# A change to a kernel

A Trainium2 kernel in raw Bass for eight cores. Each change is traced through the code before it is run; then its result is given, and at the end why.

## The inputs

From the reference program:

~~~python
kernel_name = 'mk_xattn_seq_d4_seqx_r4_e0c585'
~~~

The reference program's inputs, by name, type and shape, before any split over the cores:

~~~text
x: float32 [8, 256, 256]
ctx_1024: float32 [8, 256, 256]
mask_Bx1x1xS2_if1: int32 [8, 1, 1, 256]
mask_Bx1xSxS2_if1: int32 [8, 1, 256, 256]
L0_xattn_sa_wq: float32 [256, 256]
L0_xattn_sa_bq: float32 [256]
L0_xattn_sa_wk: float32 [256, 256]
L0_xattn_sa_bk: float32 [256]
L0_xattn_sa_wv: float32 [256, 256]
L0_xattn_sa_bv: float32 [256]
L0_xattn_sa_wo: float32 [256, 256]
L0_xattn_sa_bo: float32 [256]
L0_xattn_ca_wq: float32 [256, 256]
L0_xattn_ca_bq: float32 [256]
L0_xattn_ca_wk: float32 [256, 256]
L0_xattn_ca_bk: float32 [256]
L0_xattn_ca_wv: float32 [256, 256]
L0_xattn_ca_bv: float32 [256]
L0_xattn_ca_wo: float32 [256, 256]
L0_xattn_ca_bo: float32 [256]
L0_xattn_ffn_w1: float32 [1024, 256]
L0_xattn_ffn_b1: float32 [1024]
L0_xattn_ffn_w2: float32 [256, 1024]
L0_xattn_ffn_b2: float32 [256]
L0_xattn_ln1_g: float32 [256]
L0_xattn_ln1_b: float32 [256]
L0_xattn_ln2_g: float32 [256]
L0_xattn_ln2_b: float32 [256]
L0_xattn_ln3_g: float32 [256]
L0_xattn_ln3_b: float32 [256]
L1_xattn_e_wq: float32 [256, 256]
L1_xattn_e_wk: float32 [256, 256]
L1_xattn_e_wv: float32 [256, 256]
L1_xattn_e_wm: float32 [256, 256]
L1_xattn_e_w1: float32 [256, 512]
L1_xattn_e_w2: float32 [512, 256]
L1_xattn_e_g1: float32 [256]
L1_xattn_e_b1: float32 [256]
L1_xattn_e_g2: float32 [256]
L1_xattn_e_b2: float32 [256]
L1_xattn_d_wq0: float32 [256, 256]
L1_xattn_d_wk0: float32 [256, 256]
L1_xattn_d_wv0: float32 [256, 256]
L1_xattn_d_wm0: float32 [256, 256]
L1_xattn_d_wq1: float32 [256, 256]
L1_xattn_d_wk1: float32 [256, 256]
L1_xattn_d_wv1: float32 [256, 256]
L1_xattn_d_wm1: float32 [256, 256]
L1_xattn_d_w1: float32 [256, 512]
L1_xattn_d_w2: float32 [512, 256]
L1_xattn_d_g0: float32 [256]
L1_xattn_d_b0: float32 [256]
L1_xattn_d_g1: float32 [256]
L1_xattn_d_b1: float32 [256]
L1_xattn_d_g2: float32 [256]
L1_xattn_d_b2: float32 [256]
L2_xattn_sa_ln_g: float32 [256]
L2_xattn_sa_ln_b: float32 [256]
L2_xattn_sa_in_w: float32 [768, 256]
L2_xattn_sa_in_b: float32 [768]
L2_xattn_sa_out_w: float32 [256, 256]
L2_xattn_sa_out_b: float32 [256]
L2_xattn_ca_q_ln_g: float32 [256]
L2_xattn_ca_q_ln_b: float32 [256]
L2_xattn_ca_kv_ln_g: float32 [256]
L2_xattn_ca_kv_ln_b: float32 [256]
L2_xattn_ca_in_w: float32 [768, 256]
L2_xattn_ca_in_b: float32 [768]
L2_xattn_ca_out_w: float32 [256, 256]
L2_xattn_ca_out_b: float32 [256]
L2_xattn_moe_ln_g: float32 [256]
L2_xattn_moe_ln_b: float32 [256]
L2_xattn_router_w: float32 [8, 256]
L2_xattn_router_b: float32 [8]
L2_xattn_e_fc1_w: float32 [8, 1024, 256]
L2_xattn_e_fc1_b: float32 [8, 1024]
L2_xattn_e_fc2_w: float32 [8, 256, 1024]
L2_xattn_e_fc2_b: float32 [8, 256]
L3_xattn_mmha_wq: float32 [256, 256]
L3_xattn_mmha_wq_b: float32 [256]
L3_xattn_mmha_wk: float32 [256, 256]
L3_xattn_mmha_wk_b: float32 [256]
L3_xattn_mmha_wv: float32 [256, 256]
L3_xattn_mmha_wv_b: float32 [256]
L3_xattn_mmha_wo: float32 [256, 256]
L3_xattn_mmha_wo_b: float32 [256]
L3_xattn_mha_wq: float32 [256, 256]
L3_xattn_mha_wq_b: float32 [256]
L3_xattn_mha_wk: float32 [256, 256]
L3_xattn_mha_wk_b: float32 [256]
L3_xattn_mha_wv: float32 [256, 256]
L3_xattn_mha_wv_b: float32 [256]
L3_xattn_mha_wo: float32 [256, 256]
L3_xattn_mha_wo_b: float32 [256]
L3_xattn_ln1_g: float32 [256]
L3_xattn_ln1_b: float32 [256]
L3_xattn_ln2_g: float32 [256]
L3_xattn_ln2_b: float32 [256]
L3_xattn_ln3_g: float32 [256]
L3_xattn_ln3_b: float32 [256]
L3_xattn_ffn_w1: float32 [256, 1024]
L3_xattn_ffn_b1: float32 [1024]
L3_xattn_ffn_w2: float32 [1024, 256]
L3_xattn_ffn_b2: float32 [256]
~~~

## The kernel

This version passes the check below. Parts that the changes do not touch are left out, as marked.

~~~python
from contextlib import ExitStack
import numpy as np
import concourse.bass as bass
from concourse import mybir
F32 = mybir.dt.float32
F32R = mybir.dt.float32r
BF16 = mybir.dt.bfloat16
I32 = mybir.dt.int32
U32 = mybir.dt.uint32
ALU = mybir.AluOpType
ACT = mybir.ActivationFunctionType
AX = mybir.AxisListType
P = 128
B = 8
S = 256
D = 256
NT = S // P
NF = D // P
H = 16
DH = D // H
G = P // (2 * DH)
# ... lines 22 to 24 left out
SCALE = DH ** -0.5
# ... lines 26 to 29 left out
FIRST, SECOND, GUARD, MASK_ROW, THIRD = 0, DH, 2 * DH, 2 * DH + 2, 3 * DH
# ... lines 31 to 36 left out
UNITS = ["L0s", "L0c", "L0f1", "L0f2", "L1e", "L1ef", "L1s", "L1c", "L1df", "L2s", "L2c"] + \
        [f"E{e}{m}" for e in range(NE) for m in "12"] + ["L3s", "L3c", "L3f1", "L3f2"]
# ... lines 39 to 43 left out
ROWS = {"L0s": ["L0_xattn_sa_bv", "L0_xattn_sa_bo", "L0_xattn_ln1_g", "L0_xattn_ln1_b"],
        "L0c": ["L0_xattn_ca_bv", "L0_xattn_ca_bo", "L0_xattn_ln2_g", "L0_xattn_ln2_b"],
        "L0f": ["L0_xattn_ffn_b2", "L0_xattn_ln3_g", "L0_xattn_ln3_b"],
        "L1e": ["L1_xattn_e_g1", "L1_xattn_e_b1"], "L1ef": ["L1_xattn_e_g2", "L1_xattn_e_b2"],
        "L1s": ["L1_xattn_d_g0", "L1_xattn_d_b0"], "L1c": ["L1_xattn_d_g1", "L1_xattn_d_b1"],
        "L1df": ["L1_xattn_d_g2", "L1_xattn_d_b2"],
        "L2s": ["@L2_xattn_sa_in_b:2", "L2_xattn_sa_out_b"],
        "L2c": ["@L2_xattn_ca_in_b:2", "L2_xattn_ca_out_b"],
        "L3s": ["L3_xattn_mmha_wv_b", "L3_xattn_mmha_wo_b"],
        "L3c": ["L3_xattn_mha_wv_b", "L3_xattn_mha_wo_b"],
        "L3f": ["L3_xattn_ffn_b2"]}
RLAYERS = list(ROWS)
ROFF = {n: sum(len(ROWS[m]) for m in RLAYERS[:i]) for i, n in enumerate(RLAYERS)}
MAXROWS = 4
ROW_SLOTS = 3
COLS = ["L0_xattn_sa_bq", "L0_xattn_sa_bk", "L0_xattn_ca_bq", "L0_xattn_ca_bk",
        "@L2_xattn_sa_in_b:0", "@L2_xattn_sa_in_b:1", "@L2_xattn_ca_in_b:0", "@L2_xattn_ca_in_b:1",
        "L3_xattn_mmha_wq_b", "L3_xattn_mmha_wk_b", "L3_xattn_mha_wq_b", "L3_xattn_mha_wk_b",
        "L2_xattn_sa_ln_g", "L2_xattn_sa_ln_b", "L2_xattn_ca_q_ln_g", "L2_xattn_ca_q_ln_b",
        "L2_xattn_ca_kv_ln_g", "L2_xattn_ca_kv_ln_b", "L2_xattn_moe_ln_g", "L2_xattn_moe_ln_b",
        "L3_xattn_ln1_g", "L3_xattn_ln1_b", "L3_xattn_ln2_g", "L3_xattn_ln2_b",
        "L3_xattn_ln3_g", "L3_xattn_ln3_b"]
COFF = {}
_o = 0
for _n, _k in [(n, NF) for n in COLS] + [("L0_xattn_ffn_b1", 8), ("L3_xattn_ffn_b1", 8),
                                         ("experts", NE * FE // P), ("router_w", NF * NE), ("router_b", NE),
                                         ("iota", NE), ("key_ones", 1), ("query_ones", 1), ("even", 1), ("odd", 1), ("heads", 2 * 2 * G), ("ident", P),
                                         ("blocks", LB)]:
    COFF[_n] = _o
# ... lines 73 to 91 stand in the diff
class Mark:
    def __init__(self, sem, base):
        self.sem, self.base = sem, base
    def at(self, k):
        return self.sem, self.base + k
class Core:
    def __init__(self, nc, ctx, d):
        self.nc, self.ctx, self.d = nc, ctx, d
        sb = lambda n, s, t=F32: ctx.enter_context(nc.sbuf_tensor(n, s, t))
        def two_kinds(n, s):
            with nc.sbuf_tensor(n, s, F32) as plain:
                pass
            return plain, sb(n + "_r", s, F32R)
        self.sems, self.counts = {}, {}
        self.X = sb("X", [P, NT, D])
        self.C = sb("C", [P, NT, D])
        self.xn = sb("xn", [P, NT, D])
        self.ctx_in = sb("ctx_in", [P, NT, D])
        self.xb = sb("xb", [P, NT, D])
        self.y = sb("y", [P, NT, D])
        self.z = sb("z", [P, NT, D])
        self.xT = sb("xT", [P, NF, S])
        self.ctxT = sb("ctxT", [P, NF, S])
        self.ctxnT = sb("ctxnT", [P, NF, S])
        self.cT = sb("cT", [P, NF, S])
        self.ring, self.ring_lo = zip(*[two_kinds(f"w{i}", [P, UNIT]) for i in range(RING)])
        self.hi = [sb(f"w_hi{i}", [P, UNIT], F32R) for i in range(HI_SLOTS)]
        self.rows = [sb(f"rows{i}", [P, MAXROWS, D]) for i in range(ROW_SLOTS)]
        self.cols = sb("cols", [P, NCOLS])
        self.sel = sb("sel", [P, 4, G, P], F32R)
        self.ident = self.cols[:, COFF["ident"]:COFF["ident"] + P]
        self.ident_heads = self.ident.rearrange("p (g i x) -> p g i x", g=G, i=2)
        self.ident_bf = sb("ident_bf", [P, P], BF16)
        self.eps = sb("eps", [P, 1])
        self.exps, self.big = two_kinds("exps_sb", [P, 4 * UNIT])
        tile = lambda i: self.big[:, i * UNIT:(i + 1) * UNIT]
        self.qx = tile(0).rearrange("p (f g s) -> p f g s", f=NF, g=G)
        self.kx = tile(1).rearrange("p (f g s) -> p f g s", f=NF, g=G)
        self.e = [self.exps[:, (2 + i) * UNIT:(3 + i) * UNIT].rearrange("p (k g s) -> p k g s", k=NT, g=G) for i in range(2)]
        self.tile = lambda i: tile(i).rearrange("p (f s) -> p f s", s=S)
        self.hid_hi = [self.tile(i) for i in range(2)]
        self.hid_lo = [self.tile(2 + i) for i in range(2)]
        self.hid_l0 = self.exps[:, 2 * UNIT:3 * UNIT].rearrange("p (f s) -> p f s", s=S)
        self.hid = sb("hid", [P, FE // P, S])
        self.qh = sb("qh", [P, NF, S], F32R)
        self.ql = sb("ql", [P, NF, S], F32R)
        self.kh = sb("kh", [P, NF, S], F32R)
        self.kl = sb("kl", [P, NF, S], F32R)
        self.xh, self.xl = self.qh, self.ql
        self.vx = sb("vx", [P, NT, NF * G, 2, 2 * DH])
        self.pv_sb = sb("pv_sb", [P, NF, 2, S])
        self.picked = sb("picked", [P, NF, S])
        self.picked_odd = sb("picked_odd", [P, S])
        self.neg = [sb(f"neg{i}", [P, NT, G]) for i in range(2)]
        self.negb = [sb(f"negb{i}", [P, NT, G, 3], BF16) for i in range(2)]
        self.rcp = sb("rcp", [P, NF, S])
        self.rcp_sums = sb("rcp_sums", [P, NF, NT, 2 * G])
        self.on = sb("on", [P, NF, S])
        self.mask_q = sb("mask_q", [P, NT, S], BF16)
        self.mask_k = sb("mask_k", [P, NT, S], BF16)
        self.causal_q = sb("causal_q", [P, P], BF16)
        self.causal_k = sb("causal_k", [P, P], BF16)
        self.key_bias = sb("key_bias", [P, NT])
        self.key_row = sb("key_row", [1, S + P], F32R)
        self.stats = sb("stats", [P, NT, 6])
        self.mv = sb("mv", [P, NT, 2])
        self.lnv = sb("lnv", [P, NT])
        self.rstd = sb("rstd", [P, NT])
        self.ctx_stats = sb("ctx_stats", [P, NT, 6])
        self.ctx_mv = sb("ctx_mv", [P, NT, 2])
        self.ctx_lnv = sb("ctx_lnv", [P, NT])
        self.ctx_rstd = sb("ctx_rstd", [P, NT])
        self.psum = ctx.enter_context(nc.psum_tensor("psum", [P, 8, 512], F32))
        self.unit_in = [self.mark(f"unit_in{i}", 0) for i in range(RING)]
        self.unit_done = {}
    def mark(self, name, k):
        if name not in self.sems:
            self.sems[name] = self.ctx.enter_context(self.nc.semaphore(name))
            self.counts[name] = 0
        m = Mark(self.sems[name], self.counts[name])
        self.counts[name] += k
        return m
    def keep_warm(self, pe, n, bank):
        for _ in range(n):
            pe.matmul(self.psum[:, bank, :], self.ident_bf[:, :], self.mask_k[:, :, :].rearrange("p t s -> p (t s)"),
# ... lines 177 to 182 stand in the diff
        return self.psum[:, i, 0:S]
    def col(self, name, j=0):
        c = COFF[name] + j
        return self.cols[:, c:c + 1]
    def unit(self, name):
        return self.ring[UINDEX[name] % RING]
    def unit_ready(self, name):
        i = UINDEX[name]
        return self.unit_in[i % RING].sem, 16 * (i // RING + 1)
    def row(self, layer, j):
        return self.rows[RLAYERS.index(layer) % ROW_SLOTS][:, j, :]
    def rows_ready(self, layer):
        i = RLAYERS.index(layer)
        return self.mark(f"rows_in{i % ROW_SLOTS}", 0).sem, 16 * (i // ROW_SLOTS + 1)
class Turn:
    BANKS = 0, 2
    def __init__(self, c, src, ready, out, ln=None, by_tile=True, takes=1):
        self.c, self.src, self.ready, self.out, self.ln = c, src, ready, out, ln
        self.behind = [NT - 1 - t if by_tile else 0 for t in range(NT)]
        self.turned = c.mark("turned", NF)
        self.taken_a = c.mark("turn_taken_act", takes)
        self.taken_v = c.mark("turn_taken_dve", takes)
    def tensor(self, pe):
# ... lines 206 to 209 left out
        for t in range(NT):
            pe.wait_ge(ready, last - self.behind[t])
            for f in range(NF):
                m = pe.transpose(c.psum[:, self.BANKS[f], t * P:(t + 1) * P], self.src[:, t, f * P:(f + 1) * P], c.ident)
                if t == NT - 1:
                    m.then_inc(self.turned.sem, 1)
    def scalar(self, a):
        c = self.c
        a.wait_ge(*self.turned.at(1))
        if self.ln:
            i = a.activation(self.out[:, 0, :], c.half(self.BANKS[0]), ACT.Identity, bias=c.col(self.ln[1], 0), scale=c.col(self.ln[0], 0))
        else:
            i = a.activation(self.out[:, 0, :], c.half(self.BANKS[0]), ACT.Copy)
        i.then_inc(self.taken_a.sem, 1)
    def vector(self, v):
        c = self.c
        v.wait_ge(*self.turned.at(2))
        if self.ln:
            i = v.tensor_scalar(self.out[:, 1, :], c.half(self.BANKS[1]), c.col(self.ln[0], 1), c.col(self.ln[1], 1), ALU.mult, ALU.add)
        else:
            i = v.tensor_copy(self.out[:, 1, :], c.half(self.BANKS[1]))
# ... lines 231 to 234 left out
class SplitTurn(Turn):
# ... lines 236 to 239 left out
    def scalar(self, a):
        c = self.c
        if self.ln:
            a.wait_ge(*self.turned.at(1))
            gain = dict(bias=c.col(self.ln[1], 0), scale=c.col(self.ln[0], 0))
            a.activation(c.xh[:, 0, :], c.half(self.BANKS[0]), ACT.Identity, **gain).then_inc(self.hi_a.sem, 1)
            a.activation(self.out[:, 0, :], c.half(self.BANKS[0]), ACT.Identity, **gain).then_inc(self.taken_a.sem, 1)
            return
        for f in range(NF):
            a.wait_ge(*self.turned.at(f + 1))
            a.activation(c.xh[:, f, :], c.half(self.BANKS[f]), ACT.Copy).then_inc(self.hi_a.sem, 1)
    def vector(self, v):
        c = self.c
        if self.ln:
            v.wait_ge(*self.turned.at(NF))
            for out, mark in ((c.xh, self.hi_v), (self.out, self.taken_v)):
                v.tensor_scalar(out[:, 1, :], c.half(self.BANKS[1]), c.col(self.ln[0], 1), c.col(self.ln[1], 1),
                                ALU.mult, ALU.add).then_inc(mark.sem, 1)
        for f in range(NF):
# ... lines 259 to 262 left out
            v.tensor_tensor(c.xl[:, f, :], self.out[:, f, :] if self.ln else c.half(self.BANKS[f]),
# ... lines 264 to 310 left out
class Finish:
# ... lines 312 to 321 left out
    def gpsimd(self, pool):
# ... lines 323 to 327 left out
        pool.tensor_tensor(c.xb[:, :, :], self.state[:, :, :],
                           c.row(self.layer, row).unsqueeze(1).broadcast_to([P, NT, D]), ALU.add
# ... lines 330 to 373 left out
class Attention:
    Q_BANK, K_BANK = (3, 0), (4, 5)
    SEL_K, SEL_Q = ((6, 7), (4, 5)), ((2, 3), (6, 7))
    ROW_BANKS, GUARD_BANK, COLUMN_BANK, PV_BANK = (0, 1, 2), 3, 4, 6
# ... lines 378 to 381 left out
    def __init__(self, c, name, state_ready, bq, bk, kind, g, mask=None, ln=None, kvT=None, kv_ready=None, by_tile=True):
        self.c, self.name, self.bq, self.bk, self.mask = c, name, bq, bk, mask
        self.cross = kvT is not None
        self.V_BANK = 1 if self.cross else self.PV_BANK + 1
        self.norm = Norm(c, c.X, state_ready) if ln else None
        self.turn = Turn(c, c.xn if ln else c.X, self.norm.ready if ln else state_ready, c.xT, ln, by_tile)
        self.kvT, self.kv_ready = kvT if self.cross else c.xT, kv_ready
# ... lines 389 to 394 left out
        self.kx_a, self.kx_v = mk("kx_act", NF), mk("kx_dve", 0 if self.cross else 1)
        self.vx = mk("values", 2)
        self.scores, self.maxed = mk("scores", self.UNITS * n), mk("maxed", self.UNITS * n)
        self.neg_hi, self.neg_lo = mk("neg_hi", n), mk("neg_lo", n)
        self.neg_rows, self.guards = mk("neg_rows", n), mk("guards", n)
# ... lines 400 to 411 left out
        self.next = None
        self.ahead = []
        self.masks = {"self": (c.mask_q, c.mask_k), "causal": (c.causal_q, c.causal_k)}.get(mask)
    def queries_of(self, k):
        return slice(k * P if self.mask == "causal" else 0, S)
    def step(self, engine):
        if self.fill:
            next(self.fill[engine])
# ... lines 420 to 428 left out
    def stack(self, pe, banks, which, hi, lo, f, mask=None):
# ... lines 430 to 444 left out
    def scores_of(self, pe, out, lhs, rhs, mask, tile, seen):
        for x in range(2):
            m = pe.matmul(out[:, x, seen], lhs(x), rhs(x)[:, seen], start=x == 0, stop=mask is None, skip_group_check=True)
        if mask is not None:
            part = mask[:, tile, :] if self.mask == "self" else mask[:, :]
            at = slice(0, S) if self.mask == "self" else slice(tile * P, (tile + 1) * P)
            m = pe.matmul(out[:, :, at], self.c.ident_bf[:, :], part.unsqueeze(1).broadcast_to([P, 2, at.stop - at.start]),
                          start=False, stop=True, skip_group_check=True)
        return m
    def score_rows(self, pe, b, t, j):
# ... lines 455 to 460 left out
        elif n == 0:
            pe.wait_ge(*self.q_lo.at(NF))
            if self.cross:
                pe.wait_ge(*self.vx.at(2))
        if i == 0 and t == 0 and j == 0:
            pe.wait_ge(*self.qx_a.at(f + 1))
            pe.wait_ge(*self.kx_a.at(f + 1))
            if f == 0:
                pe.wait_ge(*self.qx_v.at(1))
                pe.wait_ge(*self.kx_v.at(0 if self.cross else 1))
# ... lines 471 to 476 left out
    def guard_rows(self, pe, b):
        c = self.c
        r = HALF * (b % 2) + GUARD
        pe.wait_ge(*self.guards.at(b))
        pe.wait_ge(*self.neg_lo.at(b + 1))
        for g in range(G):
            for t in range(NT):
                m = pe.transpose(self.guard_psum(b)[:, g, t * P:(t + 1) * P], c.negb[b % 2][:, t, g, :], c.ident_bf[:, :],
                                 tile_position=(0, r))
        m.then_inc(self.neg_rows.sem, 1)
    def guard_psum(self, b):
        r = HALF * (b % 2) + GUARD
        return self.c.psum[r:r + 3, self.GUARD_BANK, :].bitcast(BF16).rearrange("p (g s) -> p g s", s=S)
    def score_columns(self, pe, b, k):
# ... lines 491 to 494 left out
        if k == 0:
            pe.wait_ge(*self.guards.at(b + 1))
        for j in range(self.HALVES):
# ... lines 498 to 502 left out
            c.keep_warm(pe, WARM[self.name]["columns"], self.COLUMN_BANK + j)
            self.scores_of(pe, c.bank(self.COLUMN_BANK + j), lambda x: c.kx[h, f, 2 * j + x, k * P:(k + 1) * P],
                           lambda x: c.qx[h, f, 2 * j + x, :], mask, k, self.queries_of(k)).then_inc(self.keyed.sem, 1)
    def values(self, pe, b, k):
# ... lines 507 to 510 left out
        if b == 0 and not self.cross:
            pe.wait_ge(*self.vx.at(2))
# ... lines 513 to 515 left out
        for g in range(G):
            q = self.queries_of(k)
            m = pe.matmul(self.pv_psum(b, 2 * DH * g)[:, q], c.vx[:, k, f * G + g, i, :],
                          c.e[b % 2][:, k, g, q], start=k == 0, stop=k == NT - 1, tile_position=(0, 2 * DH * g),
# ... lines 520 to 522 left out
    def pv_psum(self, b, row=None):
        rows = slice(0, P) if row is None else slice(row, row + 2 * DH)
# ... lines 525 to 528 left out
    def sums(self, pe, f, i):
# ... lines 530 to 544 left out
    def product(self, pe, f):
# ... lines 546 to 550 left out
            m = pe.matmul(c.half(2 * t), c.on[:, f, t * P:(t + 1) * P], w[:, a:a + D], start=f == 0, stop=f == NF - 1,
                          skip_group_check=True)
            if f == NF - 1:
                m.then_inc(self.fin.out_psum.sem, 1)
    def sums_at(self, f):
        return self.c.psum[:, self.PV_BANK + f, 0:NT * 2 * G].rearrange("p (t h) -> p t h", t=NT)
    def spread_reciprocals(self, pe, f):
        c = self.c
        pe.wait_ge(*self.rcp_spread.at(f + 1))
        for t in range(NT):
            m = pe.matmul(c.psum[:, self.PV_BANK + f, S + t * P:S + (t + 1) * P],
                          c.rcp[:, f, t * P:(t + 1) * P], c.ident, start=True, stop=True)
        m.then_inc(self.rcp_psum.sem, 1)
    def context_keys(self, pe, f):
        pe.wait_ge(*self.c.unit_ready(self.name))
        pe.wait_ge(*self.kv_ready)
        self.k_proj(pe, f)
    def tensor(self, pe):
        c = self.c
        if self.cross:
            self.context_keys(pe, 1)
            self.v_proj(pe)
            self.stack_k(pe, 0)
        c.keep_warm(pe, WARM[self.name]["front"], self.GUARD_BANK)
# ... lines 575 to 580 stand in the diff
            self.q_proj(pe, f)
            if not self.cross:
                self.k_proj(pe, f)
        if self.start:
# ... lines 585 to 593 stand in the diff
        for n in range(len(self.ROW_BANKS)):
            self.score_rows(pe, 0, *divmod(n, self.HALVES))
        if not self.cross:
            self.stack_k(pe, 1)
        pe.wait_ge(*self.kx_a.at(1))
        pe.wait_ge(*self.kx_v.at(0 if self.cross else 1))
        if self.cross:
            self.stack_q(pe, 1)
        self.score_rows(pe, 0, 1, 1)
        if not self.cross:
            self.stack_q(pe, 1)
        self.score_rows(pe, 1, 0, 0)
        pe.wait_ge(*self.kx_a.at(NF))
        c.keep_warm(pe, WARM[self.name]["guards"], 5)
        self.guard_rows(pe, 0)
        self.score_rows(pe, 1, 0, 1)
        c.keep_warm(pe, WARM[self.name]["rows2"], 5)
        self.score_rows(pe, 1, 1, 0)
        pe.wait_ge(*self.qx_a.at(NF))
        if self.fill:
            self.step("tensor")
        c.keep_warm(pe, WARM[self.name]["rows3"], 5)
        self.score_rows(pe, 1, 1, 1)
        if self.fill:
            self.step("tensor")
# ... lines 619 to 624 stand in the diff
            if b == 0 and not self.cross:
                pe.wait_ge(*c.unit_ready(self.name))
                if self.fill:
                    pe.wait_ge(*self.values_bank)
                self.v_proj(pe)
            else:
                if self.fill:
                    self.step("tensor")
                else:
                    if b == 1 and not self.cross:
                        pe.wait_ge(*self.vx.at(2))
                    c.keep_warm(pe, WARM[self.name]["loop"], 7)
            if b:
                self.values(pe, b - 1, 0)
            self.guard_rows(pe, b + 1)
            self.score_columns(pe, b, 1)
            if ahead:
                self.score_rows(pe, b + 2, 0, 1)
                self.score_rows(pe, b + 2, 1, 0)
            if b:
                self.values(pe, b - 1, 1)
            if ahead:
                self.score_rows(pe, b + 2, 1, 1)
            if self.fill:
                if b == 0 and not self.cross:
                    pe.wait_ge(*self.vx.at(2))
                self.step("tensor")
        last = self.BLOCKS - 1
        self.score_columns(pe, last, 0)
        self.values(pe, last - 1, 0)
# ... lines 655 to 660 stand in the diff
        self.sums(pe, 1, 0)
        self.product(pe, 0)
        self.values(pe, last, 1)
        c.keep_warm(pe, WARM[self.name]["sums"], 5)
# ... lines 665 to 673 stand in the diff
        a.wait_ge(*self.k_psum.at(f + 1))
        a.activation(c.kh[:, f, :], c.half(self.K_BANK[f]), ACT.Identity, bias=c.col(self.bk, f)).then_inc(self.k_hi.sem, 1)
    def q_split(self, a, f):
        c = self.c
        a.wait_ge(*self.q_psum.at(f + 1))
        a.activation(c.qh[:, f, :], c.half(self.Q_BANK[f]), ACT.Identity, bias=c.col(self.bq, f)).then_inc(self.q_hi.sem, 1)
    def k_stacked(self, a, f):
        c = self.c
        a.wait_ge(*self.k_sel.at(f + 1))
        n = self.mine(f, self.cross)
        a.activation(c.kx[:, f, 0:n, :], self.stack_psum(self.SEL_K[f][0], n), ACT.Identity, bias=c.col("key_ones")).then_inc(self.kx_a.sem, 1)
    def q_stacked(self, a, f):
        c = self.c
        a.wait_ge(*self.q_sel.at(f + 1))
        n = self.mine(f, False)
        if self.mask == "keys":
            i = a.activation(c.qx[:, f, 0:n, :], self.stack_psum(self.SEL_Q[f][0], n), ACT.Identity, bias=c.col("query_ones"))
        else:
            i = a.activation(c.qx[:, f, 0:n, :], self.stack_psum(self.SEL_Q[f][0], n), ACT.Copy)
        i.then_inc(self.qx_a.sem, 1)
    def stack_psum(self, bank, n):
        return self.c.psum[:, bank:bank + n // 2, :].rearrange("p a (g s) -> p (a g) s", s=S)
    def mine(self, f, all_tiles):
        return G if f or all_tiles else G // 2
    def scalar(self, a):
        c = self.c
        if self.cross:
# ... lines 701 to 704 left out
        if self.cross:
            self.k_stacked(a, 0)
        for f in range(NF):
            self.q_split(a, f)
            if not self.cross:
                self.k_split(a, f)
        if not self.cross:
# ... lines 712 to 718 left out
        for _ in range(2):
            self.step("scalar")
        for b in range(self.BLOCKS):
            if b >= 2:
                a.wait_ge(*self.pv.at(b - 1))
            for k in range(NT):
                for j in range(self.HALVES):
                    a.wait_ge(*self.keyed.at(self.UNITS * b + self.HALVES * k + j + 1))
                    bias = dict(bias=c.key_bias[:, k:k + 1]) if self.mask == "keys" else {}
# ... lines 728 to 732 left out
                if b + 1 < self.BLOCKS and (b or k or self.cross):
                    self.step("scalar")
        self.take_weighted(a)
        if self.next:
            self.next.k_split(a, 0)
        self.fin.scalar(a)
    def take_guards(self, a, b):
        r = HALF * (b % 2) + GUARD
        a.wait_ge(*self.neg_rows.at(b + 1))
        a.activation(self.c.qx[r:r + 3, b // 2, :, :], self.guard_psum(b), ACT.Copy).then_inc(self.guards.sem, 1)
# ... lines 743 to 756 left out
    def spread_values(self, v):
# ... lines 758 to 760 left out
        src = c.bank(self.V_BANK).rearrange("p t (u x d) -> p t u x d", x=2, d=DH)
        bv = c.row(self.name, 0).rearrange("p (u x d) -> p u x d", x=2, d=DH)
        for x in range(2):
            v.tensor_tensor(c.vx[:, :, :, x, x * DH:(x + 1) * DH], src[:, :, :, x, :],
                            bv[:, :, x, :].unsqueeze(1).broadcast_to([P, NT, H // 2, DH]), ALU.add
                            ).then_inc(self.vx.sem, 1)
    def stacked(self, v):
        c = self.c
        if not self.cross:
# ... lines 770 to 799 left out
    def reciprocals(self, v, f):
# ... lines 801 to 804 left out
        v.tensor_copy(c.rcp[:, f, :].rearrange("p (t h d) -> p t h d", t=NT, d=DH),
                      c.rcp_sums[:, f, :, :].unsqueeze(3).broadcast_to([P, NT, 2 * G, DH])).then_inc(self.rcp_spread.sem, 1)
# ... lines 807 to 822 left out
    def vector(self, v):
# ... lines 824 to 826 left out
        if self.cross:
# ... lines 828 to 831 left out
        if self.cross:
            self.spread_values(v)
        for f in range(NF):
            self.q_rest(v, f)
            if not self.cross:
# ... lines 837 to 840 left out
        for b in range(self.BLOCKS):
            neg, negb = c.neg[b % 2], c.negb[b % 2]
            for t in range(NT):
# ... lines 844 to 849 left out
                if b == 2 and t == 0 and not self.cross:
# ... lines 851 to 854 left out
            v.tensor_reduce(negb[:, :, :, 0], neg[:, :, :].unsqueeze(3), AX.X, ALU.max).then_inc(self.neg_hi.sem, 1)
# ... lines 856 to 858 left out
        for _ in range(2):
            self.step("vector")
        self.normalise(v)
        if self.next:
            self.next.k_rest(v, 0)
# ... lines 864 to 879 left out
class FeedForward:
    BANKS = (1, 3, 4, 5, 6, 7)
    def __init__(self, c, name, units, hi_slots, hidden, state, state_ready, b1, kind, bias, g, ln=None, full=None):
        self.full = c.hid if full is None else full
        self.hid_hi, self.hid_lo = c.tile(0), c.tile(1)
        self.banks = len(self.BANKS)
# ... lines 886 to 888 left out
        self.after = None
# ... lines 890 to 900 left out
        c.unit_done[units[-1]] = self.fin.out_psum.at(NT)
    def weights(self, m):
        i = UINDEX[self.units[m]] % RING
        return self.c.hi[self.hi_slots[m]], self.c.ring_lo[i]
    def split_ahead(self, pool, m):
        c = self.c
        w = c.unit(self.units[m])
        hi, lo = self.weights(m)
        pool.wait_ge(*c.unit_ready(self.units[m]))
        if self.place_left:
            pool.wait_ge(*self.place_left[m])
        for x in range(PIECES):
            if x:
                pool.wait_ge(*self.w_lo.at(PIECES * m + x))
            pool.tensor_copy(hi[:, piece(x)], w[:, piece(x)]).then_inc(self.w_hi.sem, 1)
            pool.wait_ge(*self.w_hi.at(PIECES * m + x + 1))
            pool.tensor_tensor(lo[:, piece(x)], w[:, piece(x)], hi[:, piece(x)].bitcast(F32), ALU.subtract
                               ).then_inc(self.w_lo.sem, 1)
    def taken(self, j):
        return (self.full_a, self.full_v)[j % 2].at(j // 2 + 1)
    def tensor(self, pe):
        c, n = self.c, self.n
        if self.beside:
# ... lines 924 to 929 stand in the diff
        for j in range(n):
            if j >= self.banks:
                pe.wait_ge(*self.taken(j - self.banks))
            out = c.half(self.BANKS[j % self.banks])
            columns = [slice(k * self.hidden + j * P, k * self.hidden + (j + 1) * P) for k in range(NF)]
            for k in range(NF):
                pe.matmul(out, wh[:, columns[k]], c.xh[:, k, :], start=k == 0, stop=False)
                pe.matmul(out, wl[:, columns[k]], c.xh[:, k, :], start=False, stop=False)
            if j == 0:
                self.turn.done(pe)
            for k in range(NF):
                m = pe.matmul(out, wh[:, columns[k]], c.xl[:, k, :], start=False, stop=k == NF - 1)
            m.then_inc(self.hid_psum.sem, 1)
        if self.fill:
            next(self.fill["tensor"])
        one = len(self.units) == 1
        pe.wait_ge(*self.w_lo.at(PIECES * len(self.units)))
        wh, wl = self.weights(len(self.units) - 1)
        off = NF * self.hidden if one else 0
        for j in range(n):
            if self.after and j == n - 1:
                self.after.turn_context(pe)
            pe.wait_ge(*self.lo.at(j + 1))
            a = off + j * D
# ... lines 954 to 959 left out
    def scalar(self, a):
# ... lines 961 to 966 left out
        for j in range(self.n):
            a.wait_ge(*self.hid_psum.at(j + 1))
            bias = dict(bias=c.col(self.b1, j)) if self.b1 else {}
            src = c.half(self.BANKS[j % self.banks])
# ... lines 971 to 973 left out
        if self.fill:
            next(self.fill["scalar"])
# ... lines 976 to 978 left out
    def vector(self, v):
# ... lines 980 to 983 left out
        for j in range(self.n):
            if j % 2:
                v.wait_ge(*self.hi.at(j + 1))
                src = c.half(self.BANKS[j % self.banks])
# ... lines 988 to 995 left out
        if self.fill:
            next(self.fill["vector"])
        self.fin.vector(v)
    def gpsimd(self, pool):
        self.fin.gpsimd(pool)
        if self.fill:
            next(self.fill["gpsimd"])
    def sync(self, sp):
        pass
class LinearAttention:
    Q, K, V, KV, MSG = (1, 2), 3, 4, 5, 6
    TURNED = 1, 3
    def __init__(self, c, name, state, state_ready, g, context=None, context_ready=None):
        self.c, self.name = c, name
        self.next = None
        self.turn = Turn(c, state, state_ready, c.xT)
        self.cross = context is not None
        mk = c.mark
        if self.cross:
# ... lines 1015 to 1018 left out
        kv = "lin_context_" if self.cross else "lin_"
# ... lines 1020 to 1029 left out
        if self.cross:
# ... lines 1031 to 1034 left out
        self.MSP = c.psum[:, self.MSG:self.MSG + NT, 0:NF * LB].rearrange("p t (f n) -> p t f n", f=NF)
# ... lines 1036 to 1039 left out
    def kv(self, pe):
        pe.wait_ge(*self.ke.at(1))
        pe.wait_ge(*self.vo.at(1))
        for f in range(NF):
            for t in range(NT):
                m = pe.matmul(self.KVP[:, f, :], self.kt[:, t, f * P:(f + 1) * P], self.vo_sb[:, t, f, :], start=t == 0, stop=t == NT - 1)
        m.then_inc(self.kv_psum.sem, 1)
    def turn_context(self, pe):
        c = self.c
        pe.wait_ge(*self.context_ready)
        for f in range(NF):
            for t in range(NT):
                m = pe.transpose(c.bank(self.C_TURN)[:, f, t * P:(t + 1) * P], self.context[:, t, f * P:(f + 1) * P], c.ident)
        m.then_inc(self.c_turned.sem, 1)
    def take_context(self, a):
        a.wait_ge(*self.c_turned.at(1))
        a.activation(self.kvT[:, :, :], self.c.bank(self.C_TURN), ACT.Copy).then_inc(self.c_taken.sem, 1)
    def tensor(self, pe):
        c = self.c
        w = c.unit(self.name)
        if self.next:
            pe.wait_ge(*c.unit_ready(self.next.name))
            pe.wait_ge(*self.next.c_taken.at(1))
            self.next.k_proj(pe)
# ... lines 1064 to 1069 stand in the diff
            self.k_proj(pe)
            self.v_proj(pe)
        for f in range(NF):
            project_features(c, pe, c.half(self.Q[f]), w, 0, D, f, c.xT).then_inc(self.q_psum.sem, 1)
        if not self.cross:
            self.kv(pe)
        if self.next:
            self.next.kv(pe)
        c.keep_warm(pe, WARM[self.name]["queries"], self.MSG)
        pe.wait_ge(*self.qe.at(NF))
        pe.wait_ge(*self.bd.at(1))
        for t in range(NT):
            for f in range(NF):
                m = pe.matmul(self.MSP[:, t, f, :], self.qT[:, f, t * P:(t + 1) * P], self.bd_sb[:, f, :], start=True, stop=True)
        m.then_inc(self.msg_psum.sem, 1)
        c.keep_warm(pe, WARM[self.name]["message"], self.TURNED[0])
        pe.wait_ge(*self.ms.at(NT))
        for f in range(NF):
# ... lines 1088 to 1093 stand in the diff
                a = 3 * NF * D + f * D
                m = pe.matmul(c.half(2 * t), self.mT[:, f, t * P:(t + 1) * P], w[:, a:a + D], start=f == 0, stop=f == NF - 1,
                              skip_group_check=True)
                if f == NF - 1:
                    m.then_inc(self.fin.out_psum.sem, 1)
    def k_parts(self, a):
        k = self.c.bank(self.K)
        a.wait_ge(*self.k_psum.at(1))
        a.activation(self.t_kex, k, ACT.Exp).then_inc(self.k_ex.sem, 1)
        a.activation(self.t_krl, k, ACT.Relu).then_inc(self.k_rl.sem, 1)
    def take_values(self, a):
        a.wait_ge(*self.v_psum.at(1))
        a.activation(self.vo_sb[:, :, :, 0:P], self.c.bank(self.V).rearrange("p t (f n) -> p t f n", f=NF), ACT.Copy).then_inc(self.vo.sem, 1)
    def scalar(self, a):
        c = self.c
        if self.next:
            self.next.k_parts(a)
        self.turn.scalar(a)
        if self.next:
            self.next.take_values(a)
        if not self.cross:
            self.k_parts(a)
            self.take_values(a)
        for f in range(NF):
# ... lines 1118 to 1123 left out
    def vector(self, v):
        c = self.c
        self.turn.vector(v)
        if not self.cross:
# ... lines 1128 to 1134 left out
        if not self.cross:
            self.heads_apart(v)
        if self.next:
            self.next.heads_apart(v)
# ... lines 1139 to 1143 left out
        for t in range(NT):
            v.tensor_tensor(c.z[:, t, :].rearrange("p (f j d) -> p f j d", f=NF, d=LD),
                            self.MSP[:, t, :, 0:P].rearrange("p f (j d) -> p f j d", d=LD),
                            c.lrcp[:, t, :, :].unsqueeze(3).broadcast_to([P, NF, P // LD, LD]), ALU.mult
# ... lines 1148 to 1151 left out
    def heads_apart(self, v):
# ... lines 1153 to 1155 left out
        v.tensor_tensor(self.bd_sb[:, :, :], self.KVP, blocks.unsqueeze(1).broadcast_to([P, NF, LB]), ALU.mult).then_inc(self.bd.sem, 1)
# ... lines 1157 to 1162 left out
    def gpsimd(self, pool):
        if self.next:
            self.next.put_keys_together(pool)
# ... lines 1166 to 1168 left out
class ContextNorm:
    BANK = 7
    def __init__(self, c, context_ready):
# ... lines 1172 to 1174 left out
        self.turned, self.taken = c.mark("normed_context_turned", 1), c.mark("normed_context_taken", NF)
        self.ready = self.taken.at(NF)
    def turn(self, pe):
# ... lines 1178 to 1182 left out
        m.then_inc(self.turned.sem, 1)
    def take(self, a):
        c = self.c
        a.wait_ge(*self.turned.at(1))
# ... lines 1187 to 1192 left out
class ContextLayers:
    BANK = 7
    STEPS = 13
    def __init__(self, c, state_ready):
        self.c, self.from_ = c, state_ready
        mk = lambda name, k: c.mark("context_" + name, k)
        self.psum, self.taken = mk("psum", self.STEPS), mk("taken", self.STEPS)
        self.exp, self.keys, self.queries = mk("exp", 2), mk("keys", 2), mk("queries", 2)
        self.den, self.rcp, self.message = mk("den", NT), mk("reciprocal", NT), mk("message", NT)
# ... lines 1202 to 1205 left out
        self.bank = c.bank(self.BANK)
# ... lines 1207 to 1217 left out
    def tensor(self, pe):
# ... lines 1219 to 1243 left out
        pe.wait_ge(*self.queries.at(2))
# ... lines 1245 to 1329 left out
    def vector(self, v):
        c = self.c
        for _ in range(4):
            yield
        v.wait_ge(*self.psum.at(5))
        psum = self.bank.rearrange("p a n -> p (a n)")[:, 0:NF * LB].rearrange("p (f n) -> p f n", f=NF)
        blocks = c.cols[:, COFF["blocks"]:COFF["blocks"] + LB]
        v.tensor_tensor(c.bd[:, :, :], psum, blocks.unsqueeze(1).broadcast_to([P, NF, LB]), ALU.mult).then_inc(self.taken.sem, 1)
        yield
        for t in range(NT):
# ... lines 1340 to 1344 left out
            v.tensor_tensor(c.xn[:, t, :].rearrange("p (f j d) -> p f j d", f=NF, d=LD),
                            psum[:, :, 0:P].rearrange("p f (j d) -> p f j d", d=LD),
                            c.lrcp[:, t, :, :].unsqueeze(3).broadcast_to([P, NF, P // LD, LD]), ALU.mult
# ... lines 1348 to 1354 left out
        self.end(v, 0)
# ... lines 1356 to 1362 left out
        self.end(v, 1)
# ... lines 1364 to 1372 left out
    def end(self, v, i):
# ... lines 1374 to 1386 left out
    def gpsimd(self, pool):
        for i, (out, mark) in enumerate(((self.kt, self.keys), (self.qT, self.queries))):
# ... lines 1389 to 1395 left out
        for i, layer in enumerate(("L1e", "L1ef")):
# ... lines 1397 to 1401 left out
            pool.tensor_tensor(self.plus[i], c.C[:, :, :], c.row(layer, 1).unsqueeze(1).broadcast_to([P, NT, D]), ALU.add
                               ).then_inc(self.xb.sem, 1)
            yield
class Experts:
    NB = FE // P // 2
    BANKS = (3, 4, 5, 1)
    LAST_OUT = 0, 2
    OUT = 6
# ... lines 1410 to 1441 left out
    def place_left(self, e, m):
        if e >= self.AHEAD:
            return self.c.unit_done[f"E{e - self.AHEAD}{m + 1}"]
        return self.c.unit_done[(("L0f1", "L0f2"), ("L0f2", "L1df"))[e][m]]
    def make_hi(self, eng, copy, e, m):
        c = self.c
        who, n, _, _ = self.plan[e, m]
# ... lines 1449 to 1452 left out
    def make_lo(self, eng, e, m, at=slice(0, UNIT)):
# ... lines 1454 to 1474 left out
    def hidden(self, pe, e):
        c = self.c
        self.weights_ready(pe, e, 0)
        _, wl, wh = self.unit(e, 0)
        for j in range(self.NB):
            if e:
                pe.wait_ge(*self.gelu.at(2 * (self.NB * (e - 1) + j + 1)))
            for i in range(2):
                for k in range(NF):
                    a = k * FE + (2 * j + i) * P
                    m = three_pass(pe, c.bank(self.BANKS[j])[:, i, :], wh[:, a:a + P], wl[:, a:a + P],
                                        c.xh[:, k, :], c.xl[:, k, :], k == 0, k == NF - 1)
            m.then_inc(self.hid_psum.sem, 1)
    def output(self, pe, e):
        c = self.c
        self.weights_ready(pe, e, 1)
        _, wl, wh = self.unit(e, 1)
        if e:
            pe.wait_ge(*self.mixed.at(NT * (e + 1 if e < NE - 1 else 1)))
        for t in range(NT):
            for f in range(FE // P):
                if t == 0 and f % 2 == 0:
                    pe.wait_ge(*self.hid_lo.at(self.NB * e + f // 2 + 1))
                a = f * D
                q = slice(t * P, (t + 1) * P)
                m = three_pass(pe, self.out_psum(e, t), c.hid_hi[e % 2][:, f, q], c.hid_lo[e % 2][:, f, q],
                               wh[:, a:a + D], wl[:, a:a + D], f == 0, f == FE // P - 1)
            if e == NE - 1 and t == 0:
                m.then_inc(self.last_first.sem, 1)
        m.then_inc(self.out.sem, 1)
    def out_psum(self, e, t):
        return self.c.half(self.LAST_OUT[t] if e == NE - 1 else self.OUT + t)
    def tensor(self, pe):
# ... lines 1508 to 1513 stand in the diff
            for k in range(NF):
                a = COFF["router_w"] + k * NE
                m = pe.matmul(L[:, t, :], c.hT[:, k, t * P:(t + 1) * P], c.cols[:, a:a + NE], start=k == 0, stop=k == NF - 1)
        m.then_inc(self.lg_psum.sem, 1)
        c.keep_warm(pe, WARM["Experts"]["logits"], self.OUT)
        pe.wait_ge(*self.x_hi.at(1))
        pe.wait_ge(*self.x_lo.at(1))
        self.hidden(pe, 0)
        pe.wait_ge(*self.step.at(10))
        for t in range(NT):
            m = pe.transpose(c.psum[0:NE, 2, t * P:(t + 1) * P], c.gate[:, t, :], c.ident)
        m.then_inc(self.gate_turned.sem, 1)
        self.hidden(pe, 1)
        pe.wait_ge(*self.gateT.at(1))
        pe.wait_ge(*c.b2_in.at(16))
        for t in range(NT):
            m = pe.matmul(c.bank(0)[:, t, :], c.gateT[0:NE, t * P:(t + 1) * P], c.b2[0:NE, :], start=True, stop=True)
        m.then_inc(self.bias_psum.sem, 1)
        for e in range(NE):
            if 0 < e < NE - 1:
                self.hidden(pe, e + 1)
            self.output(pe, e)
    def scalar(self, a):
# ... lines 1537 to 1544 left out
        for e in range(NE):
            for j in range(self.NB):
# ... lines 1547 to 1549 left out
                for f in (2 * j, 2 * j + 1):
                    a.activation(c.hid[:, f, :], c.bank(self.BANKS[j])[:, f % 2, :], ACT.Gelu,
# ... lines 1552 to 1597 left out
    def gate_columns(self, v):
# ... lines 1599 to 1605 left out
        cols = lambda name: c.cols[:, COFF[name]:COFF[name] + NE].unsqueeze(1).broadcast_to([P, NT, NE])
# ... lines 1607 to 1621 left out
        for j in range(2):
            o = c.gate_one[j]
            step(v.tensor_tensor(o[:, :, :], cols("iota"), c.gate_idf[:, :, j:j + 1].broadcast_to([P, NT, NE]), ALU.is_equal))
            step(v.tensor_tensor(o[:, :, :], o[:, :, :], c.gate_w[j][:, :, :].broadcast_to([P, NT, NE]), ALU.mult))
# ... lines 1626 to 1634 left out
def program(nc, d):
    with ExitStack() as ctx:
# ... lines 1637 to 1654 left out
        c.lg_done = c.mark("logits", 1)
# ... lines 1656 to 1682 left out
        class Start:
            def sync(self, sp):
# ... lines 1685 to 1688 left out
                sp.dma_start(mi[1][:, :, :], d["mask_k"]).then_inc(mask_in.sem, 16)
# ... lines 1690 to 1702 left out
            def tensor(self, pe):
                pe.wait_ge(*set_up.at(1))
                for _ in range(WARM["start"]):
                    pe.matmul(c.psum[:, 7, :], c.mask_q[:, 0, 0:P], c.mask_k[:, :, :].rearrange("p t s -> p (t s)"), start=True, stop=True)
                pe.wait_ge(*cols_in.at(16))
                pe.wait_ge(*set_up.at(3))
            def vector(self, v):
                v.memset(c.mask_q[:, :, :], 0.0)
                v.memset(c.mask_k[:, :, :], 0.0).then_inc(set_up.sem, 1)
                v.memset(c.eps[:, :], EPS).then_inc(set_up.sem, 1)
                v.wait_ge(*cols_in.at(16))
                v.tensor_copy(c.ident_bf[:, :], c.ident).then_inc(set_up.sem, 1)
# ... lines 1715 to 1717 left out
            def gpsimd(self, pool):
                pool.memset(c.sel[:, :, :, :].bitcast(F32), 0.0).then_inc(sel_zero.sem, 1)
                pool.memset(c.vx[:, :, :, :, :], 1.0).then_inc(zeros.sem, 1)
# ... lines 1721 to 1727 left out
            def set_masks(self, v):
                v.wait_ge(*mask_in.at(64))
                for out, src in ((c.mask_q, mi[0]), (c.mask_k, mi[1])):
# ... lines 1731 to 1755 left out
        l0s = add(Attention(c, "L0s", x_in.at(16), "L0_xattn_sa_bq", "L0_xattn_sa_bk", "post", 2, mask="self", by_tile=False))
        ctxn = ContextNorm(c, ctx_taken.at(1))
        l0c = add(Attention(c, "L0c", l0s.ready, "L0_xattn_ca_bq", "L0_xattn_ca_bk", "post", 2, mask="keys",
                            kvT=c.ctxT, kv_ready=ctx_taken.at(1)))
        l0s.next, l0s.start = l0c, start
# ... lines 1761 to 1764 left out
        l0f = add(FeedForward(c, "L0f", ("L0f1", "L0f2"), (0, 1), 1024, c.X, l0c.ready, "L0_xattn_ffn_b1", "post", 0, 1, full=c.hid_l0))
        fill = dict.fromkeys(("tensor", "scalar", "vector", "gpsimd"))
# ... lines 1767 to 1772 left out
        l1s = add(LinearAttention(c, "L1s", c.X, l0f.ready, 0))
        l1c = add(LinearAttention(c, "L1c", c.X, l1s.ready, 0, context=c.C, context_ready=context.ready))
        l1s.next = l0f.after = l1c
        l1df = add(FeedForward(c, "L1df", ("L1df",), (3,), 512, c.X, l1c.ready, None, "inner", None, 0))
        l2s = add(Attention(c, "L2s", l1df.ready, "@L2_xattn_sa_in_b:0", "@L2_xattn_sa_in_b:1", "pre", 0,
                            ln=ln("L2_xattn_sa_ln")))
        l2c = add(Attention(c, "L2c", l2s.ready, "@L2_xattn_ca_in_b:0", "@L2_xattn_ca_in_b:1", "pre", 0,
                            ln=ln("L2_xattn_ca_q_ln"), kvT=c.ctxnT, kv_ready=ctxn.ready))
        l2s.next = l2c
        moe = add(Experts(c, l2c.ready, ln("L2_xattn_moe_ln")))
        l3s = add(Attention(c, "L3s", moe.ready, "L3_xattn_mmha_wq_b", "L3_xattn_mmha_wk_b", "pre", 0, mask="causal",
                            ln=ln("L3_xattn_ln1")))
        l3c = add(Attention(c, "L3c", l3s.ready, "L3_xattn_mha_wq_b", "L3_xattn_mha_wk_b", "pre", 0,
                            ln=ln("L3_xattn_ln2"), kvT=c.ctxT, kv_ready=ctx_taken.at(1)))
        l3s.next = l3c
        l3f = add(FeedForward(c, "L3f", ("L3f1", "L3f2"), (0, 1), 1024, c.X, l3c.ready, "L3_xattn_ffn_b1", "pre", 0, 0,
# ... lines 1789 to 1795 left out
        layers.update({"L0s": l0s, "L0c": l0c, "L0f": l0f, "L1e": context, "L1ef": context, "L1s": l1s, "L1c": l1c,
                       "L1df": l1df, "L2s": l2s, "L2c": l2c, "L3s": l3s, "L3c": l3c, "L3f": l3f})
        with nc.Block() as block:
            @block.sync
            def _(sp):
# ... lines 1801 to 1820 left out
            @block.tensor
            def _(pe):
# ... lines 1823 to 1827 left out
            @block.scalar
            def _(a):
# ... lines 1830 to 1832 left out
            @block.vector
            def _(v):
# ... lines 1835 to 1837 left out
            @block.gpsimd
            def _(pool):
# ... lines 1840 to 1849 left out
def heads():
    pick = np.zeros((P, 2, 2 * G), np.float32)
    for g in range(G):
        for i in range(2):
            pick[2 * DH * g + DH * (1 - i), i, 2 * g + i] = 1.0
    return pick.reshape(P, 4 * G)
def kernel(**inputs):
# ... lines 1857 to 1859 left out
    def vec(n):
        if n[0] == "@":
            n, j = n[1:].split(":")
# ... lines 1863 to 1885 left out
    cols += [operand(a["L2_xattn_router_w"].T), np.broadcast_to(a["L2_xattn_router_b"], (P, NE))]
    cols += [np.broadcast_to(np.arange(NE, dtype=np.float32), (P, NE)), half([GUARD, GUARD + 1]), half([MASK_ROW])]
    odd = (np.arange(P) // DH % 2).astype(np.float32).reshape(P, 1)
# ... lines 1889 to 1901 left out
    for b in range(B):
        mask, keys = a["mask_Bx1xSxS2_if1"][b, 0], a["mask_Bx1x1xS2_if1"][b, 0, 0]
        maps.append({
            "x": token_tiles(a["x"][b]), "ctx": token_tiles(a["ctx_1024"][b]),
            "mask_q": token_tiles(mask), "mask_k": token_tiles(mask.T),
# ... lines 1907 to 1915 left out
~~~

## The check

Each version is built for the chip and then run in the instruction-level simulator with its race detector on. The run must end, and the outputs must be finite and agree with the reference within bounds. A version can fail by a data race, a semaphore race, a deadlock, NaN or inf, wrong values, a read of memory that it has not written, or a refusal by the build. The simulator fills memory that was never written with NaN and refuses most reads of bytes that still belong to an earlier tile.

## Change 1, to the kernel above

~~~diff
--- before.py
+++ after.py
@@ -73,19 +73,25 @@
     _o += _k
 NCOLS = _o
 WARM = {
-    "L0s": dict(front=0, guards=1, rows2=1, rows3=0, loop_start=0, columns=0, loop=0, sums=0, product=2),
-    "L0c": dict(front=6, guards=1, rows2=2, rows3=0, loop_start=0, columns=1, loop=0, sums=0, product=2),
-    "L2s": dict(front=24, guards=1, rows2=0, rows3=1, loop_start=2, columns=0, loop=2, sums=1, product=2),
-    "L2c": dict(front=0, guards=1, rows2=2, rows3=0, loop_start=3, columns=0, loop=2, sums=2, product=4),
-    "L3s": dict(front=12, guards=2, rows2=1, rows3=0, loop_start=2, columns=0, loop=1, sums=0, product=2),
-    "L3c": dict(front=0, guards=0, rows2=0, rows3=2, loop_start=3, columns=0, loop=2, sums=1, product=2),
-    "L0f": dict(front=14),
-    "L1s": dict(front=0, queries=1, message=0),
-    "L1c": dict(front=7, queries=1, message=0),
-    "L1df": dict(front=10),
-    "L3f": dict(front=14),
+    "L0s": dict(front=0, turned=14, split=1, evac=6, guards=4, rows2=1, rows3=0, loop_start=0, columns=0, block=0, loop=0, end=3,
+                sums=3, spread=3, product=3),
+    "L0c": dict(front=8, turned=3, split=2, evac=5, guards=5, rows2=2, rows3=0, loop_start=0, columns=1, block=2, loop=0, end=3,
+                sums=3, spread=4, product=3),
+    "L2s": dict(front=24, turned=3, split=1, evac=5, guards=2, rows2=0, rows3=1, loop_start=2, columns=0, block=2, loop=2, end=3,
+                sums=3, spread=3, product=3),
+    "L2c": dict(front=4, turned=3, split=2, evac=5, guards=6, rows2=2, rows3=0, loop_start=3, columns=0, block=2, loop=2, end=3,
+                sums=3, spread=4, product=4),
+    "L3s": dict(front=14, turned=3, split=1, evac=5, guards=2, rows2=1, rows3=0, loop_start=2, columns=0, block=2, loop=2, end=3,
+                sums=3, spread=3, product=3),
+    "L3c": dict(front=4, turned=3, split=2, evac=5, guards=6, rows2=1, rows3=2, loop_start=3, columns=0, block=2, loop=2, end=3,
+                sums=3, spread=4, product=3),
+    "L0f": dict(front=14, turned=3),
+    "L1s": dict(front=3, turned=2, queries=2, message=6, product=1),
+    "L1c": dict(front=11, turned=3, queries=6, message=6, product=1),
+    "L1df": dict(front=12, turned=3),
+    "L3f": dict(front=14, turned=4),
     "start": 10,
-    "Experts": dict(front=18, logits=4),
+    "Experts": dict(front=18, turned=4, logits=6),
 }
 def piece(x):
     return slice(x * PIECE, (x + 1) * PIECE)
@@ -177,6 +183,10 @@
                       start=True, stop=True)
     def place(self, which, row):
         return self.sel[:, which, :, :].rearrange("p g (i n) -> p g i n", i=2)[:, :, :, row:row + DH]
+    def hum(self, pe, n):
+        for _ in range(n):
+            pe.matmul(self.psum[0:2 * DH, Attention.GUARD_BANK, :], self.ident_bf[:, 0:2 * DH],
+                      self.mask_k[:, :, :].rearrange("p t s -> p (t s)"), start=True, stop=True, tile_position=(0, 0))
     def bank(self, i, a=2):
         return self.psum[:, i, :].rearrange("p (a n) -> p a n", a=a)
     def half(self, i):
@@ -575,6 +585,7 @@
         self.turn.tensor(pe)
         if self.cross:
             self.stack_k(pe, 1)
+        c.keep_warm(pe, WARM[self.name]["turned"], self.GUARD_BANK)
         pe.wait_ge(*(self.start.first_ready if self.start else c.unit_ready(self.name)))
         self.turn.done(pe)
         for f in range(NF):
@@ -585,9 +596,13 @@
             self.start.turn_context(pe)
             for mark in self.start.selected:
                 pe.wait_ge(*mark)
+        c.keep_warm(pe, WARM[self.name]["split"], 2)
         if not self.cross:
             self.stack_k(pe, 0)
         self.stack_q(pe, 0)
+        if self.cross:
+            pe.wait_ge(*self.vx.at(2))
+        c.keep_warm(pe, WARM[self.name]["evac"], 1 if self.cross else 4)
         if self.start:
             for mark in self.start.ready:
                 pe.wait_ge(*mark)
@@ -619,6 +634,8 @@
         c.keep_warm(pe, WARM[self.name]["loop_start"], 5)
         for b in range(self.BLOCKS - 1):
             ahead = b + 2 < self.BLOCKS
+            if b:
+                c.hum(pe, WARM[self.name]["block"])
             self.score_columns(pe, b, 0)
             if ahead:
                 self.score_rows(pe, b + 2, 0, 0)
@@ -655,6 +672,7 @@
         for i in range(2):
             self.sums(pe, 0, i)
         self.values(pe, last - 1, 1)
+        c.hum(pe, WARM[self.name]["end"])
         self.score_columns(pe, last, 1)
         self.spread_reciprocals(pe, 0)
         self.values(pe, last, 0)
@@ -665,9 +683,10 @@
         self.sums(pe, 1, 1)
         if self.next:
             self.next.context_keys(pe, 0)
+        else:
+            c.keep_warm(pe, WARM[self.name]["spread"], 5)
         self.spread_reciprocals(pe, 1)
-        if not self.next:
-            c.keep_warm(pe, WARM[self.name]["product"], 5)
+        c.keep_warm(pe, WARM[self.name]["product"], 1)
         self.product(pe, 1)
     def k_split(self, a, f):
         c = self.c
@@ -924,6 +943,7 @@
             self.beside.turn(pe)
         c.keep_warm(pe, WARM[self.name]["front"], self.BANKS[0])
         self.turn.tensor(pe)
+        c.keep_warm(pe, WARM[self.name]["turned"], self.BANKS[0])
         pe.wait_ge(*self.w_lo.at(PIECES))
         self.turn.hi_done(pe)
         wh, wl = self.weights(0)
@@ -1064,6 +1084,7 @@
             self.next.v_proj(pe)
         c.keep_warm(pe, WARM[self.name]["front"], self.MSG + 1)
         self.turn.tensor(pe)
+        c.keep_warm(pe, WARM[self.name]["turned"], self.MSG + 1)
         pe.wait_ge(*c.unit_ready(self.name))
         self.turn.done(pe)
         if not self.cross:
@@ -1088,6 +1109,7 @@
             for t in range(NT):
                 m = pe.transpose(c.psum[:, self.TURNED[f], t * P:(t + 1) * P], c.z[:, t, f * P:(f + 1) * P], c.ident)
             m.then_inc(self.msg_turned.sem, 1)
+        c.keep_warm(pe, WARM[self.name]["product"], self.MSG)
         for f in range(NF):
             pe.wait_ge(*(self.mt_a, self.mt_v)[f].at(1))
             for t in range(NT):
@@ -1508,6 +1530,7 @@
         c = self.c
         c.keep_warm(pe, WARM["Experts"]["front"], self.OUT)
         self.turn.tensor(pe)
+        c.keep_warm(pe, WARM["Experts"]["turned"], self.OUT)
         self.turn.done(pe)
         L = c.psum[:, 0, 0:NT * NE].rearrange("p (t e) -> p t e", t=NT)
         for t in range(NT):
~~~

### Trace

1. Hunks in order.
 - WARM: new keys, and counts raised, among them L0s `turned=14, split=1, evac=6`, L1s `front=0` to 3, `message` 0 to 6.
 - `hum`: matmul to bank 3, partitions 0-31, reading `ident_bf` and `mask_k`.
 - Attention front: `turned` warm on bank 3.
 - After the projections: `split` warm on bank 2; `evac` warm on bank 1 (cross) or 4 (self), with a wait on `vx` for cross, ahead of `start.ready`.
 - Block loop and end: `hum`.
 - Tail: `spread` warm on bank 5, `product` warm on bank 1.
 - FeedForward: `turned` on bank 1.
 - LinearAttention: `turned` on bank 7, `product` on bank 6.
 - Experts: `turned` on bank 6.

2. Operands of `hum`. The output is `psum[0:32, 3, :]`, 512 fp32, one bank. The stationary is 128 rows by 32 bf16 columns, and the tile position (0,0) fits the output start. The guard rows sit at `HALF * (b % 2) + GUARD`; GUARD is 2*16=32. With HALF 64 (its line is left out) they start at 32 or 96, quadrants 1 and 3. The Trainium skill's PSUM page makes both collisions and the cleared bits go by bank and 32-partition quadrant, so quadrant 0 is apart from `take_guards`. The operand and its place are legal.

3. Does `hum` overwrite bank 3 data in quadrant 0? Bank 3 earlier holds Q f=0 and the second half of SEL_Q[0]. `pe.wait_ge(*self.qx_a.at(NF))` precedes the loop, and `score_rows` waits `qx_v.at(1)`. Those stacks have left the bank. Closed.

4. `evac` for cross, bank 1. V_BANK is 1, whose reader is `spread_values`, incrementing `vx` twice. The new `pe.wait_ge(*self.vx.at(2))` stands before the warm. Could that wait deadlock? In `vector`, `self.spread_values(v)` comes before the `q_rest` loop, and `v_proj` was issued by PE earlier. No cycle.

5. `evac` for self, bank 4. K_BANK[0]=4 is read by `k_split` on ACT, and presumably by the left-out `k_rest`. The printed `stack_k(pe, 0)` needs both parts of K f=0, since it stacks hi and lo; its wait lines are left out. The next writer is SEL_K[1]=(4,5), later on the same queue. No new fault appears for the bank.

6. `split`, bank 2. The turn's second half lives there; `self.turn.done(pe)` precedes the projections, and `stack_q(pe, 0)` overwrites banks 2 and 3 afterwards. For L0s a `start.turn_context(pe)` sits just before, whose bank is left out, so nothing is decided from it.

7. Tail. `spread` on bank 5: its reader is the exp of column 1, and `values(pe, last, 1)` consumes that. `product` on bank 1: its last reader is `take_weighted`, which `sums(pe, 1, 1)` waits for; `product` itself writes banks 0 and 2, and `next.context_keys(pe, 0)` writes bank 4. Both close.

8. LinearAttention. `message=6` on bank 1: Q[0] is bank 1, and `pe.wait_ge(*self.qe.at(NF))` comes before. `product` on bank 6: `pe.wait_ge(*self.ms.at(NT))` means the multiply out of MSP is done for both t. L1s `front=3` on bank 7 follows `self.next.v_proj(pe)`, whose bank for cross is set in left-out lines; this stays undecided. FeedForward `turned` repeats bank 1 right after `front` did, with only the turn (banks 0, 2) between. Experts likewise on 6.

9. Now the inputs of every warm matmul. `keep_warm` reads `self.mask_k[:, :, :]` and `ident_bf`. Who writes `mask_k`? First `v.memset(c.mask_k[:, :, :], 0.0).then_inc(set_up.sem, 1)`. Second, `set_masks` on VectorE: `v.wait_ge(*mask_in.at(64))`, then `for out, src in ((c.mask_q, mi[0]), (c.mask_k, mi[1]))`. The first is covered by `set_up.at(1)` and `set_up.at(3)`. The second overwrites the buffer while L0s is under way.

10. What did the older code do about the second write? L0s had `front=0`, so after the Start matmuls PE did not read `mask_k` until `guards=1`. That is after the loop `for mark in self.start.ready: pe.wait_ge(*mark)` and the first score rows, which use the real masks. Start's own reads of the masks carry no increment, so the earliest PE signal that can order `set_masks` behind them is `turned`, incremented by the transposes at t=1.

11. After the change PE in L0s issues: transposes (`turned` reaches 2); 14 warm matmuls reading `mask_k`; the wait on `start.first_ready`; `q_proj`/`k_proj`; `selected` waits; 1 warm read; the stacks; 6 warm reads; only then the `start.ready` waits. None of the 21 reads increments anything. Could a wait order `set_masks` before the 14 reads? No wait stands between the transposes and them, and `set_masks` cannot precede the transposes given the Start reads. So for those, safety needs VectorE to wait on something later on PE, such as `q_psum`.

12. Could the last 6 reads be safe? Either `set_masks` waits on a PE signal after them, or PE waited for the masks earlier. If the masks' mark is in `ready`, needed before score row 0, VectorE cannot wait on any score signal without a deadlock; the last signals before `evac` are `k_sel` and `q_sel`, given by the stacks in front of the 6 reads. Nothing then separates the 6 reads from the write. Only if the mark were in `selected`, with a write held back until the projections, would both groups close. The makeup of both lists is left out; `selected` stands in front of the selector matmuls, and `ready` directly in front of the mask-using rows.

13. Weighing. PSUM banks and the new wait hold where printed. The weak spot is L0s: warm matmuls reading `mask_k` between `turned` and `start.ready`, beside the VectorE write in `set_masks`. A second possible spot is bank 7 in L1s. Both would be reported as unordered accesses. The values that these warm matmuls read from `mask_k` do not reach a used result, so wrong values would not come first. The forecast is a data race on `mask_k`.

Verdict before the run: it fails with a data race (chance of passing: 27 in 100).

### Result

The version failed with a data race.

~~~text
RaceCondition: Single-core race (core 0)
WRITE(mask_k) without proper synchronization with prior op READ(mask_k) which is PE instruction #59, but this WRITE is only synchronized with PE instructions through #36.
Prior Instruction I-215 :  PE Matmult out=[dt.float32@psum_set+2048:[[4096, 128], [1, 512]]] in=[dt.bfloat16@mask_k_set:[[512, 128], [1, 512]], dt.bfloat16@ident_bf_set:[[128, 128], [1, 128]]] start_tensor_calc=True stop_tensor_calc=True tile_size=(128, 128) tile_position=(0, 0) 
Current Instruction I-4461 : DVE TensorScalarPtr out=[dt.bfloat16@mask_k_set:[[512, 128], [1, 512]]] in=[dt.int32@on_set:[[512, 128], [1, 512]], 0, -1267650600228229400000000000000] op0=AluOpType.is_equal reverse0=False op1=AluOpType.mult reverse1=False apply_transpose=False is_tensor_scalar_addr=False is_scalar_tensor_tensor=False is_tensor_tensor_scan=False negate_second_output=False  update:S[masks_set]++1
~~~

## Trying a fix

Step 12 found it: offset 2048 over 512 is bank 4, L0s `evac`. That read is PE #59; the VectorE write in `set_masks` is synchronized only through #36. The filler reads need an operand set before them and not refilled: `ident_bf`, in `keep_warm` and `hum` alike.

~~~diff
--- before.py
+++ after.py
@@ -180,5 +180,5 @@
     def keep_warm(self, pe, n, bank):
         for _ in range(n):
-            pe.matmul(self.psum[:, bank, :], self.ident_bf[:, :], self.mask_k[:, :, :].rearrange("p t s -> p (t s)"),
+            pe.matmul(self.bank(bank, 4), self.ident_bf[:, :], self.ident_bf[:, :].unsqueeze(1).broadcast_to([P, 4, P]),
                       start=True, stop=True)
     def place(self, which, row):
@@ -186,6 +186,6 @@
     def hum(self, pe, n):
         for _ in range(n):
-            pe.matmul(self.psum[0:2 * DH, Attention.GUARD_BANK, :], self.ident_bf[:, 0:2 * DH],
-                      self.mask_k[:, :, :].rearrange("p t s -> p (t s)"), start=True, stop=True, tile_position=(0, 0))
+            pe.matmul(self.psum[0:2 * DH, Attention.GUARD_BANK, :].rearrange("p (a n) -> p a n", a=4), self.ident_bf[:, 0:2 * DH],
+                      self.ident_bf[:, :].unsqueeze(1).broadcast_to([P, 4, P]), start=True, stop=True, tile_position=(0, 0))
     def bank(self, i, a=2):
         return self.psum[:, i, :].rearrange("p (a n) -> p a n", a=a)
~~~

PE waits for `set_up.at(3)`, the copy into `ident_bf`, before any of these fillers, which then no longer touch `mask_k`. Four repeats of 128 columns still give 512 outputs, and `scores_of` already streams a broadcast operand. All counts and places stay. The remaining risk is a PSUM fault that this stop hid: bank 7 in L1s after `self.next.v_proj(pe)`, or a tail bank, where left-out lines decide. Chance of passing: 74 in 100.

The patched version passed the check.

The run confirms that the access named in the race was the fault and that no hidden one stops the check, bank 7 in L1s included; it was not run on a chip. The patch cures the fault: the fillers no longer share a buffer with `set_masks`. It gives up no count, place or overlap. That `ident_bf` is not refilled rests on the printed lines. `hum` was not tested alone, so its edit is not proven necessary. No other printed place needs mending.

## Why change 1 failed

The rule is the message's: a write must be synchronised with the prior reads of the same bytes by another engine. Before the change L0s had `front=0` and no `turned`, `split` or `evac`; its next `keep_warm` came at `guards`, after the `start.ready` waits.

On a chip (not run) the torn read would only feed a scratch bank. `start=True` overwrites such data before use, by the first-matmul rule of the Trainium skill's PSUM page, and real mask users wait. Only the checker objects.

The trace in hindsight. The forecast before the run was right. Steps 9 to 12 decided it, and they hold: the second writer of `mask_k`, and the 14 + 1 + 6 = 21 unmarked reads before the `start.ready` waits. Step 12 left the outcome open on the left-out makeup of `ready` and `selected`; the result settles that the `evac` group was not covered. The message's #36 is the last projection, so the 14 `turned` reads were covered, and the one `split` read, #41, was not. Step 6 and the bank 7 doubt of steps 8 and 13 rested on left-out lines; the patched version keeps those warm matmuls and passed, so the checker found no fault there. Step 2 took `HALF` as 64, an unprinted value.

To carry over. When filler matmuls are added or moved earlier, list every other write of the buffers they read. For each one, find a signal given by the filler, or by a later matmul, transpose or explicit drain of its engine, that the writer waits for, directly or through another engine, or a wait in front of the filler that covers the write, or let the filler read a buffer that is not rewritten. A discarded result does not excuse the read from this check.
